# A change to a kernel

A Trainium2 kernel in raw Bass. Each change is traced through the code before it is run; then its result is given, and at the end why.

## The inputs

The reference program's inputs, by name, type and shape:

~~~text
x: float32 [32, 56, 256]
ctx_512: float32 [32, 1500, 64]
L0_attn_ln_w: float32 [256]
L0_attn_ln_b: float32 [256]
L0_attn_in_proj_W: float32 [96, 256]
L0_attn_conv_w: float32 [96, 1, 3]
L0_attn_conv_b: float32 [96]
L0_attn_x_proj_W: float32 [38, 96]
L0_attn_dt_proj_W: float32 [96, 6]
L0_attn_dt_proj_b: float32 [96]
L0_attn_A_log: float32 [96, 16]
L0_attn_D_param: float32 [96]
L0_attn_out_proj_W: float32 [256, 96]
L0_xattn_Wq: float32 [2048, 256]
L0_xattn_w_kc_q: float32 [16, 128, 192]
L0_xattn_w_kc_kv: float32 [16, 128, 64]
L0_xattn_W_qr: float32 [16, 192, 64]
L0_xattn_W_kr: float32 [16, 64, 64]
L0_xattn_Wo: float32 [256, 2048]
L0_ffn_gate_w: float32 [704, 256]
L0_ffn_up_w: float32 [704, 256]
L0_ffn_down_w: float32 [256, 704]
L0_ffn_gate_s: float32 [704]
L0_ffn_up_s: float32 [704]
L0_ffn_down_s: float32 [256]
L1_attn_Wq1: float32 [256, 256]
L1_attn_Wq2: float32 [256, 256]
L1_attn_Wk: float32 [256, 256]
L1_attn_Wv: float32 [256, 256]
L1_attn_Wlam: float32 [256, 16]
L1_attn_Wo: float32 [256, 256]
L1_xattn_Wq: float32 [256, 256]
L1_xattn_Wkv_expand: float32 [512, 64]
L1_xattn_Wout: float32 [256, 256]
L1_ffn_router_w: float32 [256, 32]
L1_ffn_router_bias: float32 [32]
L1_ffn_w_gate: float32 [32, 256, 128]
L1_ffn_w_up: float32 [32, 256, 128]
L1_ffn_w_down: float32 [32, 128, 256]
L1_ffn_sw_gate: float32 [256, 256]
L1_ffn_sw_up: float32 [256, 256]
L1_ffn_sw_down: float32 [256, 256]
~~~

## The kernel

This version passes the check below. Parts that the changes do not touch are left out, as marked.

~~~python
import numpy as np
import concourse.bass as bass
from concourse import mybir
from concourse.alu_op_type import AluOpType as ALU
F32 = mybir.dt.float32
F32R = mybir.dt.float32r
BF16 = mybir.dt.bfloat16
ACT = mybir.ActivationFunctionType
AX = mybir.AxisListType
NSEQ, S, D = 32, 56, 256
T = NSEQ * S
TILE = 2 * S
NT = T // TILE
CHUNK = 8 * S
NCH = T // CHUNK
TPC = CHUNK // TILE
KD = D // 128
EPS = 1e-5
DI, NS, DTR, KW = 96, 16, 6, 3
H = 16
# ... lines 21 to 28 left out
NE, NEX, NG, TOPG, TOPK, IE = 32, 34, 8, 4, 8, 128
# ... lines 30 to 34 left out
        self.sem, self.credit = nc.alloc_semaphore(name), credit
    def at(self, count):
        return count + self.credit
class Chain:
    def __init__(self, nc, name):
        self.sem, self.base, self.n = nc.alloc_semaphore(name), 0, 0
# ... lines 41 to 51 left out
def build(nc, a, out, stages=6):
    cursor = [((nc.sbuf_base + 63) // 64) * 64]
    def sb(name, shape, dt=F32):
        size = int(np.prod(shape[1:])) * (2 if dt == BF16 else 4)
        size = (size + 63) // 64 * 64
        h = nc.alloc_sbuf_tensor_at(name, shape, dt, offset=cursor[0])
        cursor[0] += size
        return h
    def sig(name, credit=0):
        s = Signal(nc, name, credit)
        if credit:
            rings.append(s)
        return s
    rings = []
    ps = nc.alloc_psum_tensor("ps", [128, 8, 512], F32)
    x_tok = sb("x_tok", [TILE, NT, D])
    feat_base = cursor[0]
    x_feat = sb("x_feat", [128, KD, T])
# ... lines 70 to 81 left out
    phase_base = cursor[0]
# ... lines 83 to 112 left out
    cursor[0] = phase_base
    q_all = sb("q_all", [128, H, T], F32R)
# ... lines 115 to 121 left out
    cursor[0] = xn_base
    a_rope = sb("a_rope", [HALFQ, 4, S])
    cursor[0] = m_end
# ... lines 125 to 131 left out
    cursor[0] = feat_base
    a_xlo = sb("a_xlo", [128, KD, T], F32R)
    cursor[0] = after_q
# ... lines 135 to 143 left out
    cursor[0] = feat_base
# ... lines 145 to 148 left out
    cursor[0] = after_q
# ... lines 150 to 159 left out
    f_y = sb("f_y", [TILE, 2, D])
    cursor[0] = phase_base
    n_w = sb("n_w", [128, 4, KD, D])
    n_lam = sb("n_lam", [128, KD, H])
    n_wo = sb("n_wo", [128, KD, D])
    z_wq = sb("z_wq", [128, KD, D])
    z_wkv = sb("z_wkv", [DC, 2 * D])
    z_wo = sb("z_wo", [128, KD, D])
    z_ctx = sb("z_ctx", [DC, T])
# ... lines 169 to 186 left out
    assert cursor[0] <= after_q - 4 * (H // 2) * D, "the last block's output weights lie beyond"
# ... lines 188 to 199 left out
    r_c2 = sb("r_c2", [TILE, NT, NG, NG])
    r_top = sb("r_top", [TILE, NT, 8])
    r_m = sb("r_m", [TILE, NT, NE])
    r_m2 = sb("r_m2", [TILE, NT, NE])
# ... lines 204 to 217 stand in the diff
    x_ld = sig("x_ld")
    tail_rdy = sig("tail_rdy", 2)
    tail_used = sig("tail_used", 2)
    ln_st = sig("ln_st")
# ... lines 222 to 224 left out
    xt_rdy = sig("xt_rdy")
# ... lines 226 to 253 left out
    n_sc, n_sub, n_exp, n_rr, n_p = sig("n_sc", 2), sig("n_sub"), sig("n_exp"), sig("n_rr", 2), sig("n_p")
    n_tr, n_te, n_pvm, n_ye, n_le = sig("n_tr"), sig("n_te", 1), sig("n_pvm", 2), sig("n_ye", 1), sig("n_le")
    r_mm = sig("r_mm", 2)
    r_cp, r_ex, r_sel, r_tr, r_te, r_st = (sig(n) for n in ("r_cp", "r_ex", "r_sel", "r_tr", "r_te", "r_st"))
# ... lines 258 to 264 stand in the diff
    import contextlib
    stack = contextlib.ExitStack()
    block = stack.enter_context(nc.Block())
    def turned(layer, t):
# ... lines 269 to 272 left out
    def _(sp):
        def store_result():
            for c in range(NCH):
                sp.wait_ge(xn_rdy.sem, xn_rdy.at(stages * NT + TPC * (c + 1)))
                sp.dma_start(out.rearrange("(t p) d -> p t d", p=TILE)[:, TPC * c:TPC * c + TPC, :],
                             x_tok[:, TPC * c:TPC * c + TPC, :]).then_inc(out_st.sem, 16)
# ... lines 279 to 292 left out
        with sp.Fori(0, NS // 2) as i:
            for j in range(2):
                n = 2 * i + j
                sp.wait_ge(m_dbu_rdy.sem, m_dbu_rdy.at(n - 1))
                sp.dma_start(m_bb[:, j, :], bc_dram[n].partition_broadcast(DI)).then_inc(m_bld[j].sem, 16)
                sp.wait_ge(m_hc.sem, m_hc.at(n - 1))
                sp.dma_start(m_cc[:, j, :], bc_dram[n + NS].partition_broadcast(DI)).then_inc(m_cld[j].sem, 16)
# ... lines 300 to 341 left out
        for dst, src in ((f_g[:], a["gate_T"].rearrange("(k p) n -> p k n", p=128)),
# ... lines 343 to 346 left out
                         (f_ds[:], a["down_s"].partition_broadcast(TILE))):
# ... lines 348 to 351 left out
        for k, name in enumerate(("N_Wq1", "N_Wq2", "N_Wk", "N_Wv")):
# ... lines 353 to 362 left out
            return
        sp.wait_ge(xt_rdy.sem, xt_rdy.at(4 * NT))
        for dst, src in ((r_w[:], a["router_w"].rearrange("(k p) n -> p k n", p=128)),
                         (r_b[:], a["router_bias"].partition_broadcast(TILE)),
# ... lines 367 to 386 stand in the diff
        ch = Chain(nc, "dve_chain")
        v = nc.vector
        def residual(k, t, bank, mul=1.0):
            dve.wait_ge(tail_rdy.sem, tail_rdy.at((k - 1) * NT + t + 1))
            v.scalar_tensor_tensor(x_tok[:, t, :], x_tok[:, t, :], mul, ps[0:TILE, bank, 0:D],
                                   ALU.mult, ALU.add).then_inc(tail_used.sem, 1)
            dve.wait_ge(tail_used.sem, tail_used.at((k - 1) * NT + t + 1))
            v.bn_stats(ln_stats[:, t, :], x_tok[:, t, :]).then_inc(ln_st.sem, 1)
        def norm(k):
# ... lines 396 to 398 left out
            v.tensor_tensor(ln_d[:], me, mo, ALU.subtract).then_inc(ch.sem, ch.one())
            v.tensor_tensor(ln_b[:], ve, vo, ALU.add).then_inc(ch.sem, ch.one())
            dve.wait_ge(ch.sem, ch.all())
            v.tensor_scalar(ln_mean[:], ln_a[:], 0.5, None, ALU.mult).then_inc(ch.sem, ch.one())
            v.tensor_tensor(ln_sq[:], ln_d[:], ln_d[:], ALU.mult).then_inc(ch.sem, ch.one())
            v.tensor_scalar(ln_b[:], ln_b[:], 1.0 / D, EPS, ALU.mult, ALU.add).then_inc(ch.sem, ch.one())
            dve.wait_ge(ch.sem, ch.all())
            v.scalar_tensor_tensor(ln_var[:], ln_sq[:], 0.25, ln_b[:], ALU.mult, ALU.add).then_inc(std_req.sem, 1)
# ... lines 407 to 409 left out
            for t in range(NT):
                if k == 0 and t >= 2:
                    dve.wait_ge(xt_mm.sem, xt_mm.at(t - 1))
                v.tensor_scalar(xn[:, t % 2, :] if k == 0 else x_tok[:, t, :], x_tok[:, t, :],
                                ln_mean[:, t:t + 1], ln_rstd[:, t:t + 1], ALU.subtract, ALU.mult
# ... lines 415 to 422 left out
        v.tensor_scalar(m_c[:], m_pad[:, :, 0:S], m_cw[:, 0:1], m_cb[:, 0:1], ALU.mult, ALU.add).then_inc(ch.sem, ch.one())
        dve.wait_ge(ch.sem, ch.all())
        v.scalar_tensor_tensor(m_c[:], m_pad[:, :, 1:1 + S], m_cw[:, 1:2], m_c[:], ALU.mult, ALU.add).then_inc(ch.sem, ch.one())
        dve.wait_ge(ch.sem, ch.all())
        v.scalar_tensor_tensor(m_c[:], m_pad[:, :, 2:2 + S], m_cw[:, 2:3], m_c[:], ALU.mult, ALU.add
# ... lines 428 to 433 left out
        v.tensor_scalar(m_a[:], m_a[:], -1.0, None, ALU.mult).then_inc(ch.sem, ch.one())
        dve.wait_ge(ch.sem, ch.all())
        v.tensor_tensor(m_u[:], flat_c, m_t2[:], ALU.mult).then_inc(m_silu.sem, 1)
        dve.wait_ge(m_silu.sem, m_silu.at(1))
        v.tensor_scalar(m_ud[:], m_u[:], m_dp[:, 0:1], None, ALU.mult).then_inc(m_silu.sem, 1)
# ... lines 439 to 444 left out
        v.tensor_tensor(m_t1[:], m_t1[:], m_t2[:], ALU.subtract).then_inc(m_abs.sem, 1)
# ... lines 446 to 450 left out
        v.tensor_tensor(m_t1[:], m_t1[:], m_sq[:], ALU.mult).then_inc(ch.sem, ch.one())
        dve.wait_ge(ch.sem, ch.all())
        v.tensor_tensor(m_sq[:], m_t1[:], m_t1[:], ALU.mult).then_inc(ch.sem, ch.one())
        dve.wait_ge(ch.sem, ch.all())
        v.tensor_scalar(m_ud2[:], m_sq[:], ATANH[-1], None, ALU.mult).then_inc(ch.sem, ch.one())
        for coef in ATANH[-2:0:-1]:
            dve.wait_ge(ch.sem, ch.all())
            v.scalar_tensor_tensor(m_ud2[:], m_ud2[:], coef, m_sq[:], ALU.add, ALU.mult).then_inc(ch.sem, ch.one())
        dve.wait_ge(ch.sem, ch.all())
        v.scalar_tensor_tensor(m_t1[:], m_ud2[:], ATANH[0], m_t1[:], ALU.add, ALU.mult).then_inc(ch.sem, ch.one())
# ... lines 461 to 464 left out
        v.tensor_scalar(flat_delta, m_t2[:], 0.001, None, ALU.mult).then_inc(m_dl.sem, 1)
        dve.wait_ge(m_dl.sem, m_dl.at(1))
        v.tensor_tensor(m_du[:], flat_delta, m_u[:], ALU.mult).then_inc(m_dl.sem, 1)
        with dve.Fori(0, NS // 2) as i:
            for j in range(2):
# ... lines 470 to 473 left out
                v.tensor_tensor_scan(m_h[:, j, :], m_da[:, j, :, :].rearrange("p a b -> p (a b)"), m_dbu[:, j, :],
                                     0.0, ALU.mult, ALU.add).then_inc(m_scan.sem, 1)
                dve.wait_ge(m_scan.sem, m_scan.at(n + 1))
                dve.wait_ge(m_cld[j].sem, m_cld[j].at(16 * (i + 1)))
                v.tensor_tensor(m_h[:, j, :], m_h[:, j, :], m_cc[:, j, :], ALU.mult).then_inc(m_hc.sem, 1)
        with dve.Fori(0, NT // 2) as i:
            for j in range(2):
                residual(1, 2 * i + j, TAIL[j], 2.0)
        norm(1)
        if stages < 2:
# ... lines 484 to 492 stand in the diff
            dve.wait_ge(a_prep_ev.sem, a_prep_ev.at(h + 1))
            v.tensor_tensor(a_wlo[:, j, :, :], ps[:, 6, 0:KD * DCQ].rearrange("p (k n) -> p k n", k=KD),
                            a_whi[:, j, :, :].bitcast(F32), ALU.subtract).then_inc(a_wl.sem, 1)
        for c in range(NCH):
            dve.wait_ge(a_xh.sem, a_xh.at(c + 1))
            cols = slice(CHUNK * c, CHUNK * c + CHUNK)
            v.tensor_tensor(a_xlo[:, :, cols], x_feat[:, :, cols], a_xhi[:, :, cols].bitcast(F32), ALU.subtract
# ... lines 500 to 506 stand in the diff
                    q = c % 2
                    dve.wait_ge(a_qb.sem, a_qb.at(u + 1))
                    dve.wait_ge(a_rt.sem, a_rt.at(u - 1))
                    for k, (half, tab) in enumerate(((0, 0), (1, 1), (1, 2), (0, 3))):
                        ins = v.tensor_tensor(
                            a_prod[:, q, k, :].rearrange("p (b s) -> p b s", s=S),
# ... lines 513 to 526 stand in the diff
                part = slice(4 * KP * r, 4 * KP * r + 4 * KP)
                v.tensor_tensor(b_klo[0:DC, j, part], ps[0:DC, r, 0:4 * KP], b_khi[0:DC, j, part].bitcast(F32),
                                ALU.subtract).then_inc(b_klev.sem, 1)
            for c in range(8):
# ... lines 531 to 538 left out
        def outputs(b, j):
# ... lines 540 to 545 left out
            for g in range(2):
                o = ps[0:TILE, g, 0:4 * (DC + 1)].rearrange("p (i d) -> p i d", i=4)
                v.tensor_tensor(b_ctx[:, j, 4 * g:4 * g + 4, :], o[:, :, 0:DC],
                                b_rs[:, j, 4 * g:4 * g + 4].unsqueeze(2).broadcast_to([TILE, 4, DC]), ALU.mult
# ... lines 550 to 568 left out
        with dve.Fori(0, NCH) as c:
            for b in range(FB):
                q, m = b % 2, (128 if b < 5 else 64)
                dve.wait_ge(f_sl.sem, f_sl.at(FB * c + b + 1))
                if b == 0:
                    dve.wait_ge(tail_rdy.sem, tail_rdy.at(2 * NT + 4 * c))
                v.scalar_tensor_tensor(f_h[0:m, b, :], ps[0:m, 2 + q, 0:CHUNK], f_us[0:m, b:b + 1],
                                       f_act[0:m, q, :], ALU.mult, ALU.mult).then_inc(f_hr.sem, 1)
            ch.enter(c, TPC)
            for s in range(TPC):
                t, j = TPC * c + s, s % 2
                dve.wait_ge(tail_rdy.sem, tail_rdy.at(2 * NT + t + 1))
                v.tensor_tensor(f_y[:, j, :], ps[0:TILE, TAIL[j], 0:D], f_ds[:], ALU.mult).then_inc(ch.sem, ch.one())
# ... lines 582 to 592 left out
        def softmax(base, t, j, ns):
# ... lines 594 to 610 left out
            else:
# ... lines 612 to 617 left out
                v.scalar_tensor_tensor(n_r[:, j, H:2 * H], n_r[:, j, H:2 * H], -1.0, n_l3[:, j, :],
                                       ALU.mult, ALU.mult).then_inc(n_rr.sem, 1)
# ... lines 620 to 664 left out
        step(v.tensor_tensor(c3(r_c2), c3(r_c2), r_lt[:].rearrange("p g e -> p (g e)").unsqueeze(1).broadcast_to(
            [TILE, NT, NG * NG]), ALU.mult))
# ... lines 667 to 669 left out
        step(v.tensor_tensor(r_m[:].rearrange("p t (g e) -> p (t g) e", e=4), quad,
                             f2(r_g3).unsqueeze(2).broadcast_to([TILE, NT * NG, 4]), ALU.mult))
# ... lines 672 to 678 left out
        step(v.tensor_tensor(r_m[:], r_m2[:], r_s[:], ALU.mult))
        step(v.tensor_reduce(r_den[:], r_m[:], AX.X, ALU.add))
        step(v.reciprocal(r_rden[:], r_den[:]))
        step(v.tensor_scalar(r_rden[:], r_rden[:], ROUTED_SCALE, None, ALU.mult))
        v.tensor_tensor(r_m2[:], r_m[:], r_rden[:].unsqueeze(2).broadcast_to([TILE, NT, NE]), ALU.mult
                        ).then_inc(r_sel.sem, 1)
        dve.wait_ge(xn_rdy.sem, xn_rdy.at(6 * NT))
        with dve.Fori(0, NCH) as c:
# ... lines 687 to 696 stand in the diff
    @block.scalar
    def _(act):
        copy = lambda dst, src, **kw: nc.scalar.activation(dst, src, ACT.Copy, **kw)
        ch = Chain(nc, "act_chain")
        def norm(k):
# ... lines 702 to 705 left out
            for p in range(NT // 2):
                act.wait_ge(xt_mm.sem, xt_mm.at(k * NT + 2 * p + 2))
                src = ps[:, XT[p % 2], 0:KD * 2 * TILE].rearrange("p (k n) -> p k n", k=KD)
                cols = slice(2 * TILE * p, 2 * TILE * p + 2 * TILE)
                if k == 0:
                    nc.scalar.activation(x_feat[:, 0, cols], src[:, 0, :], ACT.Identity,
                                         scale=m_lnw[:, 0:1], bias=m_lnb[:, 0:1])
                    nc.scalar.activation(x_feat[:, 1, cols], src[:, 1, :], ACT.Identity,
                                         scale=m_lnw[:, 1:2], bias=m_lnb[:, 1:2]).then_inc(xt_rdy.sem, 2)
                else:
                    copy(x_feat[:, :, cols], src).then_inc(xt_rdy.sem, 2)
# ... lines 717 to 719 left out
        for c in range(NCH):
            act.wait_ge(m_mm.sem, m_mm.at(c + 1))
            copy(m_pad[:, 8 * c:8 * c + 8, 1:1 + S],
# ... lines 723 to 728 left out
        for c in range(NCH):
            act.wait_ge(m_mm.sem, m_mm.at(NCH + c + 1))
            copy(m_dbc[:, CHUNK * c:CHUNK * c + CHUNK], ps[0:DTR + 2 * NS, c, 0:CHUNK]).then_inc(m_dbc_ev.sem, 1)
# ... lines 732 to 735 left out
        with act.Fori(0, NS // 2) as i:
            for j in range(2):
                n = 2 * i + j
                act.wait_ge(m_scan.sem, m_scan.at(n - 1))
                nc.scalar.activation(m_da[:, j, :, 1:S], m_delta[:, :, 1:S], ACT.Exp, scale=m_a[:, bass.ds(n, 1)]
                                     ).then_inc(m_da_rdy.sem, 1)
        act.wait_ge(m_ymm.sem, m_ymm.at(NS))
        with act.Fori(0, NCH) as c:
            for s in range(TPC):
                t, j = TPC * c + s, s % 2
                act.wait_ge(tail_rdy.sem, tail_rdy.at(t - 1))
                copy(m_y[:, j, :], ps[0:DI, c, TILE * s:TILE * s + TILE]).then_inc(m_yev.sem, 1)
# ... lines 748 to 750 left out
        def weights_out(pair, j):
            act.wait_ge(a_prep.sem, a_prep.at(2 * pair + j + 1))
            copy(a_whi[:, j, :, :], ps[:, 6, 0:KD * DCQ].rearrange("p (k n) -> p k n", k=KD))
            for e in range(2):
                copy(a_w2[:, j, :, e, :], ps[0:HALFQ, 7, 0:2 * DC].rearrange("p (k n) -> p k n", k=2))
            copy(w3[64 * j:64 * j + 64, pair, :], ps[64 * j:64 * j + 64, 7, 256:512]).then_inc(a_prep_ev.sem, 1)
        def queries_out(i, last):
# ... lines 758 to 768 stand in the diff
            if c == 0:
                weights_out(0, 0)
        with act.Fori(0, H // 2 - 1) as i:
            queries_out(i, False)
        queries_out(H // 2 - 1, True)
        def keys_out(nb, nj):
            if not (isinstance(nb, int) and nb == 0):
                act.wait_ge(b_st.sem, b_st.at(2 * KC * (nb - 1)))
            for r in range(3):
                act.wait_ge(b_rmm.sem, b_rmm.at(30 * nb + r + 1))
                for e in range(2):
                    ins = copy(b_khi[64 * e:64 * e + 64, nj, 4 * KP * r:4 * KP * r + 4 * KP],
                               ps[0:DC, r, 0:4 * KP])
                ins.then_inc(b_ktev.sem, 1)
        def rows_out(nb, nj):
            for r, n in enumerate((3, 3, 2)):
# ... lines 785 to 793 left out
        def sums_out(b):
            act.wait_ge(b_pv.sem, b_pv.at(KC * (b + 1)))
            if not (isinstance(b, int) and b == 0):
                act.wait_ge(b_otr.sem, b_otr.at(b))
            for g in range(2):
                copy(b_of[:, g, :], ps[0:DC + 1, 6 + g, 0:CHUNK]).then_inc(b_oev.sem, 1)
        def sequence(b, nb, nj):
            if not (isinstance(b, int) and b == 0):
# ... lines 802 to 809 left out
        copy(b_klo[64:128, :, :].rearrange("p a b -> p (a b)"),
             ident[64:128, MROW:MROW + 1].broadcast_to([64, 2 * KC * KP]))
        copy(b_q[64:128, :, :].rearrange("p a b -> p (a b)"), ident[64:128, 0:1].broadcast_to([64, 2 * NQ])
# ... lines 813 to 822 left out
        with act.Fori(0, NT // 2) as i:
            for j in range(2):
                t = 2 * i + j
                act.wait_ge(c_tr.sem, c_tr.at(t + 1))
                act.wait_ge(tail_rdy.sem, tail_rdy.at(NT + t - 1))
# ... lines 828 to 843 left out
        def queries_keys(base, t, j, ns):
# ... lines 845 to 852 left out
            copy(n_kf[:, j, :, :], ps[:, 1, 0:2 * TILE].rearrange("p (q n) -> p q n", n=TILE)).then_inc(n_ke.sem, 1)
# ... lines 854 to 857 left out
        def vals(base, t, j):
# ... lines 859 to 862 left out
            for e in range(2):
                ins = copy(vdst[:, :, :, e, HD * e:HD * e + HD], vsrc[:, :, :, e, :])
            ins.then_inc(n_ve.sem, 1)
        def turned_out(layer, t, g):
            act.wait_ge(n_tr.sem, n_tr.at(turned(layer, t) + g + 1))
            copy(n_pt[:, g, :], ps[0:S, 2 - 2 * (g % 2), 0:CHUNK]).then_inc(n_te.sem, 1)
# ... lines 869 to 872 left out
        def finish(layer, t, j, ns, ahead):
# ... lines 874 to 882 left out
            act.wait_ge(tail_rdy.sem, tail_rdy.at((3 + layer) * NT + t - 1))
            copy(n_yt[:, j, :, :], ps[:, 1, 256:256 + 2 * TILE].rearrange("p (k n) -> p k n", k=2)).then_inc(n_ye.sem, 1)
        act.wait_ge(n_zero.sem, n_zero.at(3))
        for layer, ns in ((0, 2), (1, 1)):
# ... lines 887 to 898 left out
                    finish(layer, t, j, ns, True)
                    vals(base, t + 2, j)
            finish(layer, NT - 2, 0, ns, True)
            finish(layer, NT - 1, 1, ns, False)
# ... lines 903 to 925 stand in the diff
        p = nc.gpsimd
        ch = Chain(nc, "pool_chain")
        p.memset(m_pad[:, :, 0:1], 0.0).then_inc(m_padz.sem, 1)
        p.memset(m_pad[:, :, S + 1:S + 2], 0.0).then_inc(m_padz.sem, 1)
        p.memset(m_da[:, :, :, 0:1], 0.0).then_inc(m_padz.sem, 1)
        pool.wait_ge(m_dl.sem, m_dl.at(2))
        with pool.Fori(0, NS // 2) as i:
            for j in range(2):
# ... lines 934 to 936 left out
                p.tensor_tensor(m_dbu[:, j, :], m_du[:], m_bb[:, j, :], ALU.mult).then_inc(m_dbu_rdy.sem, 1)
        if stages < 2:
            return
        with pool.Fori(0, H // 2) as i:
            for j in range(2):
                for c in range(NCH):
# ... lines 943 to 945 left out
                    p.tensor_tensor(a_rot[:, q, 0, :], a_prod[:, q, 0, :], a_prod[:, q, 1, :], ALU.subtract)
                    p.tensor_tensor(a_rot[:, q, 1, :], a_prod[:, q, 2, :], a_prod[:, q, 3, :], ALU.add
                                    ).then_inc(a_rt.sem, 1)
        def prepare(nb, nj):
# ... lines 950 to 952 left out
            p.tensor_tensor(b_tmp[:, :, 0:hd], kv[:, :, hd:DC], b_rope[:, 1, :, 0:hd], ALU.mult).then_inc(ch.sem, ch.one())
            p.tensor_tensor(b_tmp[:, :, hd:DC], kv[:, :, 0:hd], b_rope[:, 1, :, hd:DC], ALU.mult).then_inc(ch.sem, ch.one())
            pool.wait_ge(ch.sem, ch.all())
            p.tensor_tensor(kv, kv, b_rope[:, 0, :, :], ALU.mult).then_inc(ch.sem, ch.one())
            pool.wait_ge(ch.sem, ch.all())
            if not (isinstance(nb, int) and nb == 0):
                pool.wait_ge(b_pv.sem, b_pv.at(KC * (nb - 1)))
            p.tensor_tensor(b_kvr[:, nj, :, 0:DC], kv, b_tmp[:], ALU.add).then_inc(b_kvr_rdy.sem, 1)
            p.tensor_copy(b_q[0:DC, nj, :].rearrange("p (h s) -> p h s", s=S), q_all[0:DC, :, bass.ds(S * nb, S)]
# ... lines 962 to 981 left out
        def stationary(base, t, j, ns):
            pool.wait_ge(n_vp.sem, n_vp.at(base + t - 1))
            if ns == 2:
                p.tensor_copy(n_xf[:, j, :, :], x_feat[:, :, bass.ds(TILE * t, TILE)]).then_inc(n_xfr.sem, 1)
            else:
                p.tensor_copy(n_xf[0:DC, j, 0, :], z_ctx[:, bass.ds(TILE * t, TILE)]).then_inc(n_xfr.sem, 1)
            pool.wait_ge(n_ke.sem, n_ke.at(base + t + 1))
            pool.wait_ge(n_sc.sem, n_sc.at(base + t - 1))
            for half in range(2):
                for e in range(2):
                    ins = p.tensor_tensor(n_km[:, j, 2 * half + e, :, :],
                                          n_kf[:, j, half, S * e:S * e + S].unsqueeze(1).broadcast_to([128, 8, S]),
                                          n_hm[:].unsqueeze(2).broadcast_to([128, 8, S]), ALU.mult)
            ins.then_inc(n_kmr.sem, 1)
        def weigh(base, t, j, ns):
            pool.wait_ge(n_rr.sem, n_rr.at(base + t + 1))
            e4 = n_e[:, j, 0:2 * ns * CHUNK].rearrange("p (h k) -> p h k", k=S)
            p.tensor_tensor(e4, e4, n_r[:, j, 0:ns * H].unsqueeze(2).broadcast_to([TILE, ns * H, S]), ALU.mult
                            ).then_inc(n_p.sem, 1)
        for layer, ns in ((0, 2), (1, 1)):
# ... lines 1002 to 1004 left out
            if layer == 0:
                pool.wait_ge(xt_rdy.sem, xt_rdy.at(4 * NT))
# ... lines 1007 to 1018 left out
        pool.wait_ge(xt_rdy.sem, xt_rdy.at(6 * NT))
        p.memset(e_z[:], 0.0).then_inc(e_zr.sem, 1)
        with pool.Fori(0, NT // 2) as i:
            for j in range(2):
# ... lines 1023 to 1036 stand in the diff
        def take_waits():
            pe.sem_inc(pe_passed.sem, 1)
        def norm(k):
            if k == stages:
                return
            for t in range(NT):
                pe.wait_ge(xn_rdy.sem, xn_rdy.at(k * NT + t + 1))
                if t >= 4 or k:
                    pe.wait_ge(xt_rdy.sem, xt_rdy.at(k * NT + t - t % 2 - 2))
# ... lines 1046 to 1053 left out
        for c in range(NCH):
            pe.wait_ge(xt_rdy.sem, xt_rdy.at(TPC * (c + 1)))
            for k in range(KD):
                ins = mm(ps[0:DI, c, 0:CHUNK], m_in[:, k, :], x_feat[:, k, CHUNK * c:CHUNK * c + CHUNK],
# ... lines 1058 to 1061 left out
        for c in range(NCH):
            mm(ps[0:DTR + 2 * NS, c, 0:CHUNK], m_xp[:], m_u[:, CHUNK * c:CHUNK * c + CHUNK],
               start=True, stop=True).then_inc(m_mm.sem, 1)
        for c in range(NCH):
            pe.wait_ge(m_dbc_ev.sem, m_dbc_ev.at(c + 1))
            mm(ps[0:DI, 4 + c, 0:CHUNK], m_dt[:], m_dbc[0:DTR, CHUNK * c:CHUNK * c + CHUNK],
               start=True, stop=True).then_inc(m_mm.sem, 1)
        pe.wait_ge(m_silu.sem, m_silu.at(2))
        for c in range(NCH):
            mm(ps[0:DI, c, 0:CHUNK], ident[0:DI, 0:DI], m_ud[:, CHUNK * c:CHUNK * c + CHUNK],
               start=True, stop=False, skip_group_check=True)
        def add_state(n, j, last):
            pe.wait_ge(m_hc.sem, m_hc.at(n + 1))
            for c in range(NCH):
                ins = mm(ps[0:DI, c, 0:CHUNK], ident[0:DI, 0:DI], m_h[:, j, CHUNK * c:CHUNK * c + CHUNK],
                         start=False, stop=last, skip_group_check=True)
# ... lines 1078 to 1084 left out
        with pe.Fori(0, NT // 2) as i:
            for j in range(2):
# ... lines 1087 to 1089 left out
                mm(ps[0:TILE, TAIL[j], 0:D], m_y[:, j, :], m_out[:], start=True, stop=True).then_inc(tail_rdy.sem, 1)
# ... lines 1091 to 1093 left out
        pe.wait_ge(xt_rdy.sem, xt_rdy.at(2 * NT))
        def join(pair, j):
# ... lines 1096 to 1098 left out
            for k in range(KD):
                mm(ps[:, 6, DCQ * k:DCQ * k + DCQ], a_wq[:, j, 128 * k:128 * k + 128], a_wkq[:, j, :],
                   start=True, stop=True)
            for k in range(2):
                mm(ps[0:HALFQ, 7, DC * k:DC * k + DC], a_wqr[:, j, HALFQ * k:HALFQ * k + HALFQ], a_wkr[:, j, :],
                   start=True, stop=True)
            mm(ps[64 * j:64 * j + 64, 7, 256:512], a_wkv[:, j, :], a_wo[:, j, :], start=True, stop=True
               ).then_inc(a_prep.sem, 1)
        def latent(i, j, c):
# ... lines 1108 to 1111 left out
            cols = slice(CHUNK * c, CHUNK * c + CHUNK)
            for half in range(2):
                rows = slice(HALFQ * half, HALFQ * half + HALFQ)
                parts = [(w[:, j, k, rows], x[:, k, cols]) for k in range(KD)
                         for w, x in ((a_whi, a_xhi), (a_whi, a_xlo), (a_wlo, a_xhi))]
# ... lines 1117 to 1144 stand in the diff
            take_waits()
            for r in range(3):
                for q in range(4):
                    ins = nc.tensor.transpose(ps[0:DC, r, KP * q:KP * q + KP], b_kvr[:, nj, 4 * r + q, 0:DC],
                                              ident[0:KP, 0:KP])
                ins.then_inc(b_rmm.sem, 1)
        def row_scores(nb, nj, i, outputs_before):
            pe.wait_ge(b_q_rdy.sem, b_q_rdy.at(nb + 1))
            for r in range(3):
# ... lines 1154 to 1159 left out
                mm(ps[0:TILE, r, 0:4 * KP], b_q[0:MROW, nj, TILE * i:TILE * i + TILE],
# ... lines 1161 to 1170 left out
        def maxima_rows(nb, nj):
            pe.wait_ge(b_mxc.sem, b_mxc.at(nb + 1))
            for r, n in enumerate((3, 3, 2)):
                for q in range(n):
                    ins = mm(ps[0:1, r, TILE * q:TILE * q + TILE], b_mx[:, nj, 3 * r + q:3 * r + q + 1],
                             ident[0:TILE, 0:TILE], start=True, stop=True)
                ins.then_inc(b_rmm.sem, 1)
        def key_scores(b, j, c):
            for g in range(2):
                pe.wait_ge(b_exp.sem, b_exp.at(2 * KC * b + 2 * c + g - 2))
                bank = ps[0:KP, 3 + (2 * c + g) % 3, 0:CHUNK]
                mm(bank, b_khi[:, j, KP * c:KP * c + KP],
                   q_all[:, 8 * g:8 * g + 8, bass.ds(S * b, S)], start=True, stop=False)
                mm(bank, b_klo[:, j, KP * c:KP * c + KP],
# ... lines 1185 to 1193 left out
        def sequence(b, j, nb, first=False):
# ... lines 1195 to 1223 left out
        with pe.Fori(0, NT // 2) as i:
# ... lines 1225 to 1232 left out
            for j in range(2):
# ... lines 1234 to 1239 left out
                ins.then_inc(tail_rdy.sem, 1)
# ... lines 1241 to 1243 left out
        pe.wait_ge(xt_rdy.sem, xt_rdy.at(3 * NT))
        pe.wait_ge(w_ld[2].sem, w_ld[2].at(7 * 16))
        with pe.Fori(0, NCH) as c:
# ... lines 1247 to 1258 left out
            for s in range(TPC):
                pe.wait_ge(tail_used.sem, tail_used.at(2 * NT + TPC * c + s - 1))
# ... lines 1261 to 1264 left out
                ins.then_inc(tail_rdy.sem, 1)
# ... lines 1266 to 1317 left out
        def attend(layer, t, j, ahead):
# ... lines 1319 to 1354 left out
            for k in range(KD):
                ins = mm(ps[0:TILE, 7, 0:D], n_yt[:, j, k, :], wo[:, k, :], start=k == 0, stop=k == KD - 1)
            ins.then_inc(tail_rdy.sem, 1)
# ... lines 1358 to 1360 left out
        for layer, ns in ((0, 2), (1, 1)):
# ... lines 1362 to 1364 left out
            pe.wait_ge(xt_rdy.sem, xt_rdy.at((4 + layer) * NT))
# ... lines 1366 to 1384 left out
        with pe.Fori(0, NT // 2) as i:
            for j in range(2):
                t = 2 * i + j
                pe.wait_ge(r_cp.sem, r_cp.at(t + 1))
                for k in range(KD):
                    ins = mm(ps[0:TILE, 0, bass.ds(NE * t, NE)], r_xf[:, j, k, :], r_w[:, k, :],
# ... lines 1391 to 1393 left out
        for c in range(NCH):
            for s in range(TPC):
                ins = nc.tensor.transpose(ps[0:NE, c, TILE * s:TILE * s + TILE], r_m2[:, TPC * c + s, :],
                                          ident[0:TILE, 0:TILE])
# ... lines 1398 to 1420 stand in the diff
                mm(ps[:, 4 + g, 0:CHUNK], e_z[:, 0:128], e_z[:], start=True, stop=False, skip_group_check=True)
            gate_up(0, 0)
            with pe.Fori(0, NEX // 2 - 1) as i:
# ... lines 1424 to 1427 left out
            gate_up(NEX - 1, 1)
            down(NEX - 2, 0)
            down(NEX - 1, 1, True)
            pe.wait_ge(e_yev.sem, e_yev.at(2 * (c + 1)))
            for s in range(TPC):
                pe.wait_ge(tail_used.sem, tail_used.at(5 * NT + TPC * c + s - 1))
                for g in range(2):
                    ins = nc.tensor.transpose(ps[0:TILE, 6 + s % 2, 128 * g:128 * g + 128],
                                              e_y[:, g, TILE * s:TILE * s + TILE], ident[:])
                ins.then_inc(tail_rdy.sem, 1)
# ... lines 1438 to 1443 left out
def _tables():
    sq, cq = _rope(S, DCQ)
    ropeq = np.stack([cq[:, :HALFQ].T, sq[:, :HALFQ].T, cq[:, HALFQ:].T, sq[:, HALFQ:].T], axis=1)
# ... lines 1447 to 1450 left out
    return {"c_ident": np.eye(128, dtype=np.float32),
# ... lines 1452 to 1455 left out
            "c_ones": np.ones((NEX - NE, T), np.float32)}
# ... lines 1457 to 1498 left out
~~~

## The check

Each version is built for the chip and then run in the instruction-level simulator with its race detector on. The run must end, and the outputs must be finite and agree with the reference within bounds. A version can fail by a data race, a semaphore race, a deadlock, NaN or inf, wrong values, a read of memory that it has not written, or a refusal by the build. The simulator fills memory that was never written with NaN and refuses most reads of bytes that still belong to an earlier tile. The race detector takes semaphore waits and drains, with what follows from them, as order. Queue order serves between TensorE's matmuls and transposes, except in the row-tile case below; on another engine it does not order a compute instruction's write after an earlier compute instruction's read, whatever the distance. It also counts as data races, when nothing orders them, two engines on one PSUM bank and 32-partition quadrant, reads included; two matmuls from different row tiles of one tiling mode into one bank and quadrant; and two Pool instructions in which different Q7 cores both read or both write the same 16 partitions, the cores being counted from each operand's start partition. A wait on an engine's compute instruction covers its earlier compute instructions. Most reads of SBUF or PSUM bytes last written under another tensor's name are refused, padding included.

## Change 1, to the kernel above

~~~diff
--- before.py
+++ after.py
@@ -204,14 +204,24 @@
     r_den = sb("r_den", [TILE, NT])
     r_rden = sb("r_rden", [TILE, NT])
     r_wt = sb("r_wt", [NEX, T])
+    cursor[0] = phase_base
+    e_xhi = sb("e_xhi", [128, KD, T], F32R)
     e_wgu = sb("e_wgu", [128, 2, 2 * D])
     e_wd = sb("e_wd", [128, 2, D])
+    e_guhi = sb("e_guhi", [128, 2, 2 * D], F32R)
+    e_gulo = sb("e_gulo", [128, 2, 2 * D], F32R)
+    e_dhi = sb("e_dhi", [128, 2, D], F32R)
+    e_dlo = sb("e_dlo", [128, 2, D], F32R)
     e_tw = sb("e_tw", [128, 2, CHUNK])
     e_act = sb("e_act", [128, 2, CHUNK])
-    e_aw = sb("e_aw", [128, 2, CHUNK])
+    e_up = sb("e_up", [128, 2, CHUNK])
     e_h = sb("e_h", [128, 2, CHUNK])
+    e_hhi = sb("e_hhi", [128, 2, CHUNK], F32R)
+    e_hlo = sb("e_hlo", [128, 2, CHUNK], F32R)
     e_z = sb("e_z", [1, CHUNK])
     e_y = sb("e_y", [128, 2, CHUNK])
+    cursor[0] = feat_base
+    e_xlo = sb("e_xlo", [128, KD, T], F32R)
     bc_dram = nc.dram_tensor("bc_rows", (2 * NS, T), F32, kind="Internal").ap()
     ctx_dram = nc.dram_tensor("ctx_rows", (T, H, DC), F32, kind="Internal").ap()
     rw_dram = nc.dram_tensor("route_rows", (NEX, T), F32, kind="Internal").ap()
@@ -258,7 +268,10 @@
     e_ld = [sig(f"e_ld{j}") for j in range(2)]
     e_tld = [sig(f"e_tld{j}") for j in range(2)]
     e_dld = [sig(f"e_dld{j}") for j in range(2)]
-    e_gu, e_sl, e_awr, e_hr, e_dn = sig("e_gu", 2), sig("e_sl", 2), sig("e_awr", 2), sig("e_hr", 2), sig("e_dn", 2)
+    e_xh, e_xl = sig("e_xh"), sig("e_xl")
+    e_guh, e_gul, e_dh, e_dl = sig("e_guh"), sig("e_gul"), sig("e_dh"), sig("e_dl")
+    e_gu, e_sl, e_upr, e_hr, e_dn = sig("e_gu", 2), sig("e_sl", 2), sig("e_upr", 2), sig("e_hr", 2), sig("e_dn", 2)
+    e_hh, e_hl = sig("e_hh"), sig("e_hl", 2)
     e_yev, e_zr = sig("e_yev", 1), sig("e_zr")
     pe_passed = sig("pe_passed")
     out_st = sig("out_st")
@@ -367,20 +380,35 @@
                          (r_lt[:], a["c_lower"].partition_broadcast(TILE))):
             sp.dma_start(dst, src).then_inc(w_ld[5].sem, 16)
         sp.dma_start(r_wt[NE:NEX, :], a["c_ones"]).then_inc(w_ld[5].sem, 16)
+        def load_weights(c, e, j):
+            u = NEX * c + e
+            if not isinstance(u, int):
+                sp.wait_ge(e_gul.sem, e_gul.at(u - 1))
+            sp.dma_start(e_wgu[:, j, :], a["W_exp"][e][:, 0:2 * D]).then_inc(e_ld[j].sem, 16)
+            if not isinstance(u, int):
+                sp.wait_ge(e_dl.sem, e_dl.at(u - 1))
+            sp.dma_start(e_wd[:, j, :], a["W_exp"][e][:, 2 * D:3 * D]).then_inc(e_dld[j].sem, 16)
+        def load_routing(c, e, j):
+            sp.wait_ge(e_upr.sem, e_upr.at(NEX * c + e - 1))
+            sp.dma_start(e_tw[:, j, :], rw_dram[e, bass.ds(CHUNK * c, CHUNK)].partition_broadcast(128)
+                         ).then_inc(e_tld[j].sem, 16)
+        sp.wait_ge(xt_rdy.sem, xt_rdy.at(6 * NT))
+        for j in range(2):
+            load_weights(0, j, j)
         sp.wait_ge(r_te.sem, r_te.at(NCH))
         sp.dma_start(rw_dram, r_wt[:]).then_inc(r_st.sem, 16)
         sp.wait_ge(r_st.sem, r_st.at(16))
-        with sp.Fori(0, NCH) as c:
+        for j in range(2):
+            load_routing(0, j, j)
+        with sp.Fori(1, NEX // 2) as i:
+            for j in range(2):
+                load_routing(0, 2 * i + j, j)
+                load_weights(0, 2 * i + j, j)
+        with sp.Fori(1, NCH) as c:
             with sp.Fori(0, NEX // 2) as i:
                 for j in range(2):
-                    u = NEX * c + 2 * i + j
-                    sp.wait_ge(e_gu.sem, e_gu.at(u - 1))
-                    sp.dma_start(e_wgu[:, j, :], a["W_exp"][2 * i + j][:, 0:2 * D]).then_inc(e_ld[j].sem, 16)
-                    sp.wait_ge(e_awr.sem, e_awr.at(u - 1))
-                    sp.dma_start(e_tw[:, j, :], rw_dram[2 * i + j, bass.ds(CHUNK * c, CHUNK)].partition_broadcast(128)
-                                 ).then_inc(e_tld[j].sem, 16)
-                    sp.wait_ge(e_dn.sem, e_dn.at(u - 1))
-                    sp.dma_start(e_wd[:, j, :], a["W_exp"][2 * i + j][:, 2 * D:3 * D]).then_inc(e_dld[j].sem, 16)
+                    load_routing(c, 2 * i + j, j)
+                    load_weights(c, 2 * i + j, j)
         store_result()
     @block.vector
     def _(dve):
@@ -484,9 +512,9 @@
             return
         dve.wait_ge(w_ld[1].sem, w_ld[1].at(16))
         def query_rest(i, v_):
-            j, c = v_ // NCH, v_ % NCH
+            j, c = v_ // NCH % 2, v_ % NCH
             dve.wait_ge(a_qhi.sem, a_qhi.at(8 * i + v_ + 1))
-            rest = q_all[64:128, 2 * i + j, CHUNK * c:CHUNK * c + CHUNK]
+            rest = q_all[64:128, 2 * i + v_ // NCH, CHUNK * c:CHUNK * c + CHUNK]
             v.tensor_tensor(rest, ps[64:128, 4 + c % 2, 0:CHUNK], rest.bitcast(F32), ALU.subtract
                             ).then_inc(a_qev.sem, 1)
         def weights_rest(h, j):
@@ -500,7 +528,7 @@
                             ).then_inc(a_xl.sem, 1)
             if c == 0:
                 weights_rest(0, 0)
-        def rotate(i, last):
+        def rotate(i, first=False, last=False):
             for j in range(2):
                 for c in range(NCH):
                     u = 8 * i + 4 * j + c
@@ -513,14 +541,16 @@
                             ps[0:HALFQ, 2 * q + half, 0:CHUNK].rearrange("p (b s) -> p b s", s=S),
                             a_rope[:, tab, :].unsqueeze(1).broadcast_to([HALFQ, 8, S]), ALU.mult)
                     ins.then_inc(a_pr.sem, 1)
-                    if c == 2 and not (last and j == 1):
+                    if j or c > 1 or not first:
+                        query_rest(i, 4 * j + c - 2)
+                    if c == 1 and not (last and j == 1):
                         weights_rest(2 * i + j + 1, 1 - j)
-                    if j or c:
-                        query_rest(i, 4 * j + c - 1)
-            query_rest(i, 7)
-        with dve.Fori(0, H // 2 - 1) as i:
-            rotate(i, False)
-        rotate(H // 2 - 1, True)
+        rotate(0, first=True)
+        with dve.Fori(1, H // 2 - 1) as i:
+            rotate(i)
+        rotate(H // 2 - 1, last=True)
+        query_rest(H // 2 - 1, 6)
+        query_rest(H // 2 - 1, 7)
         def maxima(b, j, done=None):
             for r in range(3):
                 dve.wait_ge(b_ktev.sem, b_ktev.at(3 * b + r + 1))
@@ -687,10 +717,18 @@
             with dve.Fori(0, NEX // 2) as i:
                 for j in range(2):
                     u = NEX * c + 2 * i + j
-                    dve.wait_ge(e_awr.sem, e_awr.at(u + 1))
-                    dve.wait_ge(e_dn.sem, e_dn.at(u - 1))
-                    v.tensor_tensor(e_h[:, j, :], e_aw[:, j, :], ps[:, 2 + j, 0:CHUNK], ALU.mult
-                                    ).then_inc(e_hr.sem, 1)
+                    dve.wait_ge(e_gu.sem, e_gu.at(u + 1))
+                    dve.wait_ge(e_tld[j].sem, e_tld[j].at(8 * (u - j) + 16))
+                    dve.wait_ge(e_hr.sem, e_hr.at(u - 1))
+                    v.tensor_tensor(e_up[:, j, :], ps[:, 2 + j, 0:CHUNK], e_tw[:, j, :], ALU.mult
+                                    ).then_inc(e_upr.sem, 1)
+                    dve.wait_ge(e_sl.sem, e_sl.at(u + 1))
+                    dve.wait_ge(e_upr.sem, e_upr.at(u + 1))
+                    dve.wait_ge(e_hl.sem, e_hl.at(u - 1))
+                    v.tensor_tensor(e_h[:, j, :], e_up[:, j, :], e_act[:, j, :], ALU.mult).then_inc(e_hr.sem, 1)
+                    dve.wait_ge(e_hh.sem, e_hh.at(u + 1))
+                    v.tensor_tensor(e_hlo[:, j, :], e_h[:, j, :], e_hhi[:, j, :].bitcast(F32), ALU.subtract
+                                    ).then_inc(e_hl.sem, 1)
             for s in range(TPC):
                 residual(6, TPC * c + s, 6 + s % 2)
         norm(6)
@@ -758,11 +796,11 @@
             for j in range(2):
                 for c in range(NCH):
                     u = 8 * i + 4 * j + c
+                    if c == 0 and not (last and j == 1):
+                        weights_out(i + j, 1 - j)
                     act.wait_ge(a_qq.sem, a_qq.at(u + 1))
                     copy(q_all[:, 2 * i + j, CHUNK * c:CHUNK * c + CHUNK], ps[:, 4 + c % 2, 0:CHUNK]
                          ).then_inc(a_qhi.sem, 1)
-                    if c == 0 and not (last and j == 1):
-                        weights_out(i + j, 1 - j)
         for c in range(NCH):
             cols = slice(CHUNK * c, CHUNK * c + CHUNK)
             copy(a_xhi[:, :, cols], x_feat[:, :, cols]).then_inc(a_xh.sem, 1)
@@ -903,23 +941,53 @@
             norm(4 + layer)
         if stages < 6:
             return
+        def gate_up_leading(u, j):
+            act.wait_ge(e_ld[j].sem, e_ld[j].at(8 * (u - j) + 16))
+            act.wait_ge(e_gu.sem, e_gu.at(u - 1))
+            copy(e_guhi[:, j, :], e_wgu[:, j, :]).then_inc(e_guh.sem, 1)
+        def down_leading(u, j):
+            act.wait_ge(e_dld[j].sem, e_dld[j].at(8 * (u - j) + 16))
+            act.wait_ge(e_dn.sem, e_dn.at(u - 1))
+            copy(e_dhi[:, j, :], e_wd[:, j, :]).then_inc(e_dh.sem, 1)
+        def expert(u, j, last=False):
+            act.wait_ge(e_gu.sem, e_gu.at(u + 1))
+            act.wait_ge(e_hr.sem, e_hr.at(u - 1))
+            nc.scalar.activation(e_act[:, j, :], ps[:, j, 0:CHUNK], ACT.Silu).then_inc(e_sl.sem, 1)
+            if not last:
+                gate_up_leading(u + 2, j)
+            act.wait_ge(e_hr.sem, e_hr.at(u + 1))
+            act.wait_ge(e_dn.sem, e_dn.at(u - 1))
+            copy(e_hhi[:, j, :], e_h[:, j, :]).then_inc(e_hh.sem, 1)
+            if not (last and j == 1):
+                down_leading(u + 1, 1 - j)
+        def outputs_out(c):
+            act.wait_ge(e_dn.sem, e_dn.at(NEX * (c + 1)))
+            act.wait_ge(tail_rdy.sem, tail_rdy.at(5 * NT + TPC * c))
+            for g in range(2):
+                copy(e_y[:, g, :], ps[:, 4 + g, 0:CHUNK]).then_inc(e_yev.sem, 1)
+        for c in range(NCH):
+            cols = slice(CHUNK * c, CHUNK * c + CHUNK)
+            copy(e_xhi[:, :, cols], x_feat[:, :, cols]).then_inc(e_xh.sem, 1)
+        gate_up_leading(0, 0)
+        gate_up_leading(1, 1)
+        down_leading(0, 0)
         act.wait_ge(r_mm.sem, r_mm.at(NT))
         nc.scalar.activation(r_m[:].rearrange("p a b -> p (a b)"), ps[0:TILE, 0, :], ACT.Exp, scale=-1.0
                              ).then_inc(r_ex.sem, 1)
         for c in range(NCH):
             act.wait_ge(r_tr.sem, r_tr.at(c + 1))
             copy(r_wt[0:NE, CHUNK * c:CHUNK * c + CHUNK], ps[0:NE, c, 0:CHUNK]).then_inc(r_te.sem, 1)
-        with act.Fori(0, NCH) as c:
+        with act.Fori(0, NCH - 1) as c:
             with act.Fori(0, NEX // 2) as i:
                 for j in range(2):
-                    u = NEX * c + 2 * i + j
-                    act.wait_ge(e_gu.sem, e_gu.at(u + 1))
-                    act.wait_ge(e_awr.sem, e_awr.at(u - 1))
-                    nc.scalar.activation(e_act[:, j, :], ps[:, j, 0:CHUNK], ACT.Silu).then_inc(e_sl.sem, 1)
-            act.wait_ge(e_dn.sem, e_dn.at(NEX * (c + 1)))
-            act.wait_ge(tail_rdy.sem, tail_rdy.at(5 * NT + TPC * c))
-            for g in range(2):
-                copy(e_y[:, g, :], ps[:, 4 + g, 0:CHUNK]).then_inc(e_yev.sem, 1)
+                    expert(NEX * c + 2 * i + j, j)
+            outputs_out(c)
+        with act.Fori(0, NEX // 2 - 1) as i:
+            for j in range(2):
+                expert(NEX * (NCH - 1) + 2 * i + j, j)
+        for j in range(2):
+            expert(NEX * NCH - 2 + j, j, last=True)
+        outputs_out(NCH - 1)
         norm(6)
     @block.gpsimd
     def _(pool):
@@ -1023,14 +1091,27 @@
                 t = 2 * i + j
                 pool.wait_ge(r_mm.sem, r_mm.at(t - 1))
                 p.tensor_copy(r_xf[:, j, :, :], x_feat[:, :, bass.ds(TILE * t, TILE)]).then_inc(r_cp.sem, 1)
-        with pool.Fori(0, NCH) as c:
-            with pool.Fori(0, NEX // 2) as i:
-                for j in range(2):
-                    u = NEX * c + 2 * i + j
-                    pool.wait_ge(e_sl.sem, e_sl.at(u + 1))
-                    pool.wait_ge(e_tld[j].sem, e_tld[j].at(8 * (u - j) + 16))
-                    pool.wait_ge(e_hr.sem, e_hr.at(u - 1))
-                    p.tensor_tensor(e_aw[:, j, :], e_act[:, j, :], e_tw[:, j, :], ALU.mult).then_inc(e_awr.sem, 1)
+        for c in range(NCH):
+            pool.wait_ge(e_xh.sem, e_xh.at(c + 1))
+            cols = slice(CHUNK * c, CHUNK * c + CHUNK)
+            p.tensor_tensor(e_xlo[:, :, cols], x_feat[:, :, cols], e_xhi[:, :, cols].bitcast(F32), ALU.subtract
+                            ).then_inc(e_xl.sem, 1)
+        def gate_up_rest(u, j):
+            pool.wait_ge(e_guh.sem, e_guh.at(u + 1))
+            p.tensor_tensor(e_gulo[:, j, :], e_wgu[:, j, :], e_guhi[:, j, :].bitcast(F32), ALU.subtract
+                            ).then_inc(e_gul.sem, 1)
+        def down_rest(u, j):
+            pool.wait_ge(e_dh.sem, e_dh.at(u + 1))
+            p.tensor_tensor(e_dlo[:, j, :], e_wd[:, j, :], e_dhi[:, j, :].bitcast(F32), ALU.subtract
+                            ).then_inc(e_dl.sem, 1)
+        gate_up_rest(0, 0)
+        gate_up_rest(1, 1)
+        down_rest(0, 0)
+        with pool.Fori(0, NEX * NCH // 2 - 1) as i:
+            for j in range(2):
+                gate_up_rest(2 * i + j + 2, j)
+                down_rest(2 * i + j + 1, 1 - j)
+        down_rest(NEX * NCH - 1, 1)
     @block.tensor
     def _(pe):
         mm = nc.tensor.matmul
@@ -1117,28 +1198,30 @@
                 for n, (w, x) in enumerate(parts):
                     ins = mm(ps[0:HALFQ, 2 * q + half, 0:CHUNK], w, x, start=n == 0, stop=n == len(parts) - 1)
             ins.then_inc(a_qb.sem, 1)
-        def query(i, j, c):
-            u, q = 8 * i + 4 * j + c, c % 2
+        def query(i, v_):
+            u, j, q = 8 * i + v_, v_ // NCH % 2, v_ % 2
             pe.wait_ge(a_rt.sem, a_rt.at(u + 1))
             pe.wait_ge(a_qev.sem, a_qev.at(u - 1))
             for half in range(2):
                 ins = mm(ps[:, 4 + q, 0:CHUNK], a_w2[:, j, half, :, :].rearrange("p e d -> p (e d)"),
                          a_rot[:, q, half, :], start=half == 0, stop=half == 1)
             ins.then_inc(a_qq.sem, 1)
-        def two_heads(i, last):
+        def two_heads(i, first=False, last=False):
             for u in range(2 * NCH):
                 latent(i, u // NCH, u % NCH)
-                if u:
-                    query(i, (u - 1) // NCH, (u - 1) % NCH)
+                if u >= 2 or not first:
+                    query(i, u - 2)
                 if u == 1:
                     join(i, 1)
                 if u == NCH + 1 and not last:
                     join(i + 1, 0)
-            query(i, 1, NCH - 1)
         join(0, 0)
-        with pe.Fori(0, H // 2 - 1) as i:
-            two_heads(i, False)
-        two_heads(H // 2 - 1, True)
+        two_heads(0, first=True)
+        with pe.Fori(1, H // 2 - 1) as i:
+            two_heads(i)
+        two_heads(H // 2 - 1, last=True)
+        query(H // 2 - 1, 6)
+        query(H // 2 - 1, 7)
         def key_transposes(nb, nj):
             pe.wait_ge(b_kvr_rdy.sem, b_kvr_rdy.at(nb + 1))
             pe.wait_ge(b_row.sem, b_row.at(3 * nb))
@@ -1398,23 +1481,28 @@
             ins.then_inc(r_tr.sem, 1)
         pe.wait_ge(r_te.sem, r_te.at(NCH))
         pe.wait_ge(e_zr.sem, e_zr.at(1))
+        pe.wait_ge(e_xl.sem, e_xl.at(NCH))
         with pe.Fori(0, NCH) as c:
             def gate_up(e, j):
                 u = NEX * c + e
-                pe.wait_ge(e_ld[j].sem, e_ld[j].at(8 * (u - j) + 16))
+                pe.wait_ge(e_gul.sem, e_gul.at(u + 1))
                 pe.wait_ge(e_sl.sem, e_sl.at(u - 1))
-                pe.wait_ge(e_hr.sem, e_hr.at(u - 1))
+                pe.wait_ge(e_upr.sem, e_upr.at(u - 1))
                 for w in range(2):
-                    for k in range(KD):
-                        ins = mm(ps[:, 2 * w + j, 0:CHUNK], e_wgu[:, j, D * w + 128 * k:D * w + 128 * k + 128],
-                                 x_feat[:, k, bass.ds(CHUNK * c, CHUNK)], start=k == 0, stop=k == KD - 1)
+                    cols = [slice(D * w + 128 * k, D * w + 128 * k + 128) for k in range(KD)]
+                    parts = [(m[:, j, cols[k]], x[:, k, bass.ds(CHUNK * c, CHUNK)]) for k in range(KD)
+                             for m, x in ((e_guhi, e_xhi), (e_guhi, e_xlo), (e_gulo, e_xhi))]
+                    for n, (m, x) in enumerate(parts):
+                        ins = mm(ps[:, 2 * w + j, 0:CHUNK], m, x, start=n == 0, stop=n == len(parts) - 1)
                 ins.then_inc(e_gu.sem, 1)
             def down(e, j, last=False):
-                pe.wait_ge(e_dld[j].sem, e_dld[j].at(8 * (NEX * c + e - j) + 16))
-                pe.wait_ge(e_hr.sem, e_hr.at(NEX * c + e + 1))
+                pe.wait_ge(e_dl.sem, e_dl.at(NEX * c + e + 1))
+                pe.wait_ge(e_hl.sem, e_hl.at(NEX * c + e + 1))
                 for g in range(2):
-                    ins = mm(ps[:, 4 + g, 0:CHUNK], e_wd[:, j, 128 * g:128 * g + 128], e_h[:, j, :],
-                             start=False, stop=last, skip_group_check=True)
+                    parts = ((e_dhi, e_hhi), (e_dhi, e_hlo), (e_dlo, e_hhi))
+                    for n, (m, h) in enumerate(parts):
+                        ins = mm(ps[:, 4 + g, 0:CHUNK], m[:, j, 128 * g:128 * g + 128], h[:, j, :],
+                                 start=False, stop=last and n == 2, skip_group_check=True)
                 ins.then_inc(e_dn.sem, 1)
             pe.wait_ge(e_yev.sem, e_yev.at(2 * c))
             for g in range(2):
~~~

### Trace

1. The diff, in order.
 - Allocation: the cursor returns to `phase_base` for `e_xhi` and the other `e_` tensors. `e_aw` becomes `e_up`, leading and rest copies are added, and `e_xlo` goes at `feat_base`.
 - Signals: `e_xh, e_xl, e_guh, e_gul, e_dh, e_dl, e_hh` have no credit; `e_upr` and `e_hl` have credit 2; `e_awr` is gone.
 - SP: `load_weights` and `load_routing`, with a peeled first pair.
 - DVE: `query_rest` lags two units, `weights_rest` moves to c == 1, and the expert loop makes `e_up`, `e_h`, `e_hlo`.
 - ACT: `weights_out` moves before the copy; leading copies, `expert` and `outputs_out` are added.
 - Pool: `e_xlo` in four chunks, then the weight rests, in place of the `e_aw` product.
 - PE: `query` lags two units; the `gate_up` and `down` products come in three parts, with banks 0 to 3 and 4, 5 unchanged.

2. Space. T = 1792, CHUNK = 448, NT = 16. `e_xhi` takes 14336 bytes. The six raw and split weight tensors take 4096+2048+4096+4096+2048+2048 = 18432. Six activation tensors take 21504, `e_z` 1792, `e_y` 3584. The sum is 59648 bytes from `phase_base`, and `q_all` there held 16*1792*4 = 114688. Capacity is not in question. Where the `r_` tensors start is in lines left out, so their overlap with this range cannot be decided.

3. Do the early loads into `e_wgu` overrun live bytes of the earlier blocks? SP waits `xt_rdy.at(6 * NT)`, which follows the sixth norm and so the attention blocks' tails. The printed order closes it for the `n_` and `z_` weights.

4. Query pipeline. In trip i = 1, u = 0, PE issues latent 8, then `query(1, -2)`: u = 6, `j = -2 // 4 % 2 = 1`, q = 0. `query(1, -1)` gives unit 7, j = 1, q = 1. `query_rest(1, -1)` has c = 3 and head 2*1-1 = 1. The indices are right. `join(i, 1)` stands after `query(i, -1)`, the last reader of `a_w2` slot 1. TensorE matmuls complete in program order, so `a_prep` covers that reader.
 Does moving `weights_out(i, 1)` before the copy of unit 8i close a cycle? It needs `join(i, 1)`, behind latent 8i+1 and query 8i-1. That query needs `a_rt` 8i and old `a_qev` counts, fed by ACT copies already made. DVE's `weights_rest` at unit 8i+1 comes after its products for that unit. No cycle appears. Slot 0 is joined at u = 5 after `query(i, 3)`, its last reader. After the last pair, queries 6 and 7 and rests 6 and 7 are issued once each.

5. Expert loads. For u = 2, `load_routing` waits `e_upr` for one product, and `load_weights` waits `e_gul.at(1)` and `e_dl.at(1)`: Pool has read slot 0, and ACT's copy came before it through `e_guh`. `e_ld[j].at(8 * (u - j) + 16)` gives 16 at u = 0 and 32 at u = 2, one load per slot in flight. At u = 34 the threshold is 288 = 18*16, the eighteenth load into slot 0. The counts close.

6. Expert ring, middle trip u = 10. ACT overwrites `e_act` slot 0 after `e_hr.at(9)`, which includes product 8. DVE overwrites `e_h` after `e_hl.at(9)`: rest 8 has read it, and rest 8 waited for `e_hh` 8. `e_hhi` is overwritten after `e_dn.at(9)`, down 8 included. `e_hlo` follows `e_hh` 10, which carries that same `e_dn` wait. `e_gulo` follows `e_guh`, whose copy waited `e_gu.at(u - 1)`. `e_dlo` inherits `e_dn` likewise.

7. Deadlock there? `down_leading(u + 1)` waits `e_dn.at(u)`, which is down u-1. PE issues it once `e_dl` and `e_hl` for u-1 exist, and both lie earlier in their queues. The last pass skips `gate_up_leading` for units 136 and 137 and `down_leading(136)`; Pool's loop runs to gate 135 and down 134, then `down_rest(135)`. The counts match NEX * NCH = 136.

8. PSUM. `e_up` reads bank 2+j after `e_gu`, and the next write there waits `e_upr.at(u - 1)`. Silu reads bank j, guarded by `e_sl`. Banks 4 and 5 still get a zeroing matmul and then accumulate, with `stop` only on n == 2 of the last part. The F32R operands are written by ACT, DVE and Pool under their own names before PE reads them.

9. `e_xlo` lies at `feat_base`, and `feat_base = cursor[0]` stands directly before `x_feat = sb("x_feat", [128, KD, T])`. Both are [128, 2, 1792] of 4 bytes, so each `e_xlo` chunk overwrites the same columns of `x_feat`. Who reads `x_feat` late? ACT's `copy(e_xhi[:, :, cols], x_feat[:, :, cols])` does, and Pool waits `e_xh.at(c + 1)` for it; that reader is ordered. The element-wise in-place read of the subtraction is its own operand.

10. The other late reader is the router loop on Pool: `p.tensor_copy(r_xf[:, j, :, :], x_feat[:, :, bass.ds(TILE * t, TILE)]).then_inc(r_cp.sem, 1)`. Is it ordered before the overwrite? Its wait is `r_mm.at(t - 1)`. At t = 0 credit meets it; at t = 8 seven matmuls have finished; at t = 15 fourteen have, those for tiles 0 to 13. Each followed its `r_cp`, so copies 0 to 13 are known complete on Pool. Nothing yet covers copies 14 and 15.

11. The new loop follows directly. Chunk 3 writes columns 1344 to 1791 of `e_xlo`; copies 14 and 15 read `x_feat` columns 1568 to 1679 and 1680 to 1791, in both k halves. The only wait before the write is `pool.wait_ge(e_xh.sem, e_xh.at(c + 1))`, value 4. ACT increments `e_xh` after its own copies, placed ahead of its `r_mm.at(NT)` wait. Those copies wait on no `r_cp` or `r_mm`, and cannot bring in Pool's copies 14 and 15. Earlier `e_xlo` increments go to `e_xl`, on which only PE waits.

12. Does the Pool queue supply the order? The check says that outside TensorE, queue order does not order a write after an earlier read, at any distance. The Trainium skill's GPSIMD page also says that completion of one Pool instruction does not hold back the next. Each core handles its own partitions, so the values may come out right on silicon, but no wait or drain stands between. Chunks 0 to 2 touch tiles 0 to 11, all covered by step 10, so the conflict is confined to chunk 3.

13. Weighing. The expert ring, loads and query pipeline close on their printed waits, and the placement of `r_` stays undecided. The unordered Pool read of `x_feat` tiles 14 and 15 against the Pool write of `e_xlo` chunk 3 depends on no timing: no path of semaphores joins them. Forecast: the race detector reports a data race on SBUF there.

Verdict before the run: it fails with a data race (chance of passing: 8 in 100).

### Result

The version failed with a data race.

~~~text
RaceCondition: Single-core race (core 0)
READ(x_feat_50) without proper synchronization with prior op WRITE(x_feat_50) which is Activation instruction #1830, but this READ is only synchronized with Activation instructions through #1829.
Prior Instruction I-3679 : ACT Activation out=[dt.float32@x_feat_50_set+1344:[[3584, 128], [1792, 2], [1, 224]]] in=[dt.float32@ps_set+3072:[[4096, 128], [1, 448]], 0, 1, 0] func=ActivationFunctionType.Copy  update:S[xt_rdy]+=2
Current Instruction I-3685 : ACT Activation out=[dt.float32r@e_xhi_175_set+1344:[[3584, 128], [1792, 2], [1, 448]]] in=[dt.float32@x_feat_50_set+1344:[[3584, 128], [1792, 2], [1, 448]], 0, 1, 0] func=ActivationFunctionType.Copy  update:S[e_xh]++1
~~~

## Trying a fix

The message names two ACT instructions. The earlier, I-3679, is the copy of `norm(5)` for p = 6: it writes `x_feat` columns 1344 to 1567 in both k halves and adds 2 to `xt_rdy`. The later, I-3685, is the new `e_xhi` copy for c = 3, reading columns 1344 to 1791. ACT is known complete only through #1829, and the write is #1830. The new copies have no wait on `xt_rdy`; queue order does not supply it. They need all six norms, `xt_rdy.at(6 * NT)`, once before the loop, which covers p = 7 too. The same missing self-wait stands on Pool: copies 14 and 15 into `r_xf` read `x_feat` columns that `e_xlo` chunk 3 overwrites, as steps 10 to 12 found. There `r_cp.at(NT)` supplies the order.

~~~diff
--- before.py
+++ after.py
@@ -966,4 +966,5 @@
             for g in range(2):
                 copy(e_y[:, g, :], ps[:, 4 + g, 0:CHUNK]).then_inc(e_yev.sem, 1)
+        act.wait_ge(xt_rdy.sem, xt_rdy.at(6 * NT))
         for c in range(NCH):
             cols = slice(CHUNK * c, CHUNK * c + CHUNK)
@@ -1092,4 +1093,5 @@
                 pool.wait_ge(r_mm.sem, r_mm.at(t - 1))
                 p.tensor_copy(r_xf[:, j, :, :], x_feat[:, :, bass.ds(TILE * t, TILE)]).then_inc(r_cp.sem, 1)
+        pool.wait_ge(r_cp.sem, r_cp.at(NT))
         for c in range(NCH):
             pool.wait_ge(e_xh.sem, e_xh.at(c + 1))
~~~

Eight ACT copies of 2 bring `xt_rdy` to 96 = 6 * NT before the new reads, and sixteen Pool copies bring `r_cp` to 16 before `e_xlo` is written. Each wait counts increments made earlier in its own queue, so neither closes a cycle, and no space changes. What remains is a later fault that the first one hid: the unprinted placement of the `r_` tensors against the range from `phase_base`. The printed expert counts close, so a pass is likely. Chance of passing: 83 in 100.

The patched version passed the check.

The run confirms the two waits together and the expert ring behind them; the patched version was not run on a chip. It cures the ACT fault and gives up nothing of the change, only the freedom to start those copies before the last norm copies finish and the `e_xlo` chunks before the last `r_xf` copies finish. The Pool wait was never tested alone. The eight ACT copies of the forecast are those of `norm(5)`: they add 16 and take `xt_rdy` from 80 to 96.

## Why change 1 failed

The deciding rule comes from the message: a read on ACT needs a wait or an explicit drain that covers an earlier ACT write of the same bytes. Before the change no `e_xhi` loop stood there to need one. The chunks before the last were covered only indirectly: PE at t = 14 waits for `k * NT + 12`, and ACT waits `xt_mm` for the last pair.

Whether a chip is harmed is unclear. The Trainium skill's VectorE page reports stale same-engine reads, removed there by one intervening op; here several copies intervene.

The trace in hindsight. The outcome was reached by a wrong cause: the trace blamed Pool's `r_xf` reads against the `e_xlo` write, while the message names ACT's write and read of `x_feat`. Step 9 was the turning point: it checked the `e_xhi` copy only against the later overwrite and not against the norm's writes before it. Steps 10 and 11 recount correctly, and by the check's queue rule that second race likely stood too, though no run showed it. The patched version does not have it, since `pool.wait_ge(r_cp.sem, r_cp.at(NT))` stands before the loop. The older `a_xhi` loop has its order by another path: after chunk 0, `weights_out(0, 0)` waits `a_prep`, which PE raises after `xt_rdy.at(2 * NT)`. Step 2's doubt on the place of the `r_` tensors rests on left-out lines; the pass showed no fault from it.

To carry over. When a new instruction reads a buffer that the same non-TensorE engine has just filled, count how far that engine's own waits reach into the writes; a ring's lagging wait can leave the last pairs uncovered.
